# New slots for the even tile's gate projection and its sigmoid in the steady-state recurrence loop (TensorE and ScalarE programs)

A Trainium2 kernel in raw Bass, reviewed for correctness before it was run.

## The reference

~~~python
import numpy as np
import jax
import jax.numpy as jnp
def _softmax(x, axis=-1):
    return jax.nn.softmax(x, axis=axis)
def _gelu(x):
    return jax.nn.gelu(x, approximate=True)
def _silu(x):
    return jax.nn.silu(x)
def _sigmoid(x):
    return jax.nn.sigmoid(x)
def _layernorm(x, axis=-1, eps=1e-05):
    m = jnp.mean(x, axis=axis, keepdims=True)
    v = jnp.var(x, axis=axis, keepdims=True)
    return (x - m) / jnp.sqrt(v + eps)
def _scatter_add(tgt, idx, src, axis=0):
    return tgt.at[idx].add(src)
def _segment_sum(src, seg, n):
    return jax.ops.segment_sum(src, seg, n)
kernel_name = 'mk_decoder_postln_d1_seqx_r4_a7d312'
def setup_inputs(seed: int=0):
    np.random.seed(seed)
    _w = jnp.asarray
    def _rec_inputs():
        import jax
        import jax.numpy as jnp
        _rk = jax.random.key(seed)
        x = 7.22e-05 + 1 * jax.random.normal(jax.random.fold_in(_rk, 1), (16, 128, 256), jnp.float32)
        _lenS = 128 - jax.random.randint(jax.random.fold_in(_rk, 7), (16,), 0, max(1, 128 // 4) + 1, jnp.int32)
        _lenS2 = 128 - jax.random.randint(jax.random.fold_in(_rk, 8), (16,), 0, max(1, 128 // 4) + 1, jnp.int32)
        _ctx_1024P = jax.random.normal(jax.random.fold_in(_rk, 11), (16, 16, 256), jnp.float32)
        _ctx_1024c = jax.random.dirichlet(jax.random.fold_in(_rk, 511), 0.3 * jnp.ones((16,), jnp.float32), (16, 128))
        _ctx_1024t = jnp.einsum('bsk,bkd->bsd', _ctx_1024c, _ctx_1024P)
        _ctx_1024t = _ctx_1024t * jax.lax.rsqrt(jnp.mean(jnp.square(_ctx_1024t)) + 1e-12) * 0.953939
        ctx_1024 = 4.13588e-05 + 0.999923 * (_ctx_1024t + 0.3 * jax.random.normal(jax.random.fold_in(_rk, 611), (16, 128, 256), jnp.float32))
        return (x, ctx_1024)
    x, ctx_1024 = _rec_inputs()
    def _L0_attn_setup():
        import jax, jax.numpy as jnp
        import numpy as np
        DIM, SSM, RNN = (256, 64, 128)
        key = jax.random.key(seed)
        ks = jax.random.split(key, 16)
        s = 0.02
        B, N = (8, 512)
        return {'x': jax.random.normal(ks[0], (B, N, DIM), jnp.float32), 'A': jax.random.normal(ks[1], (SSM, SSM), jnp.float32) * s, 'Bw': jax.random.normal(ks[2], (SSM, DIM), jnp.float32) * s, 'Bb': jnp.zeros((SSM,), jnp.float32), 'Cw': jax.random.normal(ks[3], (DIM, SSM), jnp.float32) * s, 'Cb': jnp.zeros((DIM,), jnp.float32), 'Dw': jax.random.normal(ks[4], (DIM, DIM), jnp.float32) * s, 'Db': jnp.zeros((DIM,), jnp.float32), 'W_ih': jax.random.normal(ks[5], (3 * RNN, DIM), jnp.float32) * s, 'b_ih': jnp.zeros((3 * RNN,), jnp.float32), 'W_hh': jax.random.normal(ks[6], (3 * RNN, RNN), jnp.float32) * s, 'b_hh': jnp.zeros((3 * RNN,), jnp.float32), 'proj_w': jax.random.normal(ks[7], (DIM, RNN), jnp.float32) * s, 'proj_b': jnp.zeros((DIM,), jnp.float32), 'gate_w': jax.random.normal(ks[8], (2, DIM), jnp.float32) * s, 'gate_b': jnp.zeros((2,), jnp.float32)}
    _L0_attn_all = _L0_attn_setup()
    _L0_attn_in = {k: v for k, v in _L0_attn_all.items() if k in ('A', 'Bw', 'Bb', 'Cw', 'Cb', 'Dw', 'Db', 'W_ih', 'b_ih', 'W_hh', 'b_hh', 'proj_w', 'proj_b', 'gate_w', 'gate_b')}
    del _L0_attn_all
    def _L0_xattn_setup():
        import jax, jax.numpy as jnp
        import numpy as np
        THETA = 10000.0
        SCALE_BASE = 512.0
        GAMMA = 0.96875
        def _dup_interleave(x):
            return jnp.repeat(x, 2, axis=-1)
        def _xpos(x, offset, inverse_scale):
            L, d = (x.shape[-2], x.shape[-1])
            half = d // 2
            base = (jnp.arange(0, d, 2, dtype=x.dtype) + 0.4 * d) / (1.4 * d)
            pos = jnp.arange(offset, offset + L, dtype=x.dtype)
            scale = base[None, :] ** (pos[:, None] / SCALE_BASE)
            freqs = 1.0 / THETA ** (jnp.arange(half, dtype=x.dtype) / half)
            sin_in = pos[:, None] * freqs[None, :]
            if inverse_scale:
                scale = 1.0 / scale
            sin = _dup_interleave(jnp.sin(sin_in) * scale)
            cos = _dup_interleave(jnp.cos(sin_in) * scale)
            rot = jnp.stack((-x[..., 1::2], x[..., ::2]), axis=-1).reshape(x.shape)
            return x * cos + rot * sin
        def _decay_mask(L, gamma, dtype):
            u = jnp.arange(L, dtype=dtype)[:, None]
            v = jnp.arange(L, dtype=dtype)[None, :]
            return jnp.where(u >= v, gamma ** (u - v), jnp.zeros((), dtype))
        key = jax.random.key(seed)
        ks = jax.random.split(key, 6)
        B, L, E = (2, 1024, 256)
        query = jax.random.normal(ks[0], (B, L, E), jnp.float32)
        k_in = jax.random.normal(ks[1], (B, L, E), jnp.float32)
        value = jax.random.normal(ks[2], (B, L, E), jnp.float32)
        s = 1.0 / np.sqrt(E)
        Wq = jax.random.normal(ks[3], (E, E), jnp.float32) * s
        Wk = jax.random.normal(ks[4], (E, E), jnp.float32) * s
        Wv = jax.random.normal(ks[5], (E, E), jnp.float32) * s
        return {'query': query, 'key': k_in, 'value': value, 'Wq': Wq, 'Wk': Wk, 'Wv': Wv}
    _L0_xattn_all = _L0_xattn_setup()
    _L0_xattn_in = {k: v for k, v in _L0_xattn_all.items() if k in ('Wq', 'Wk', 'Wv')}
    del _L0_xattn_all
    def _L0_ffn_setup():
        import jax, jax.numpy as jnp
        import numpy as np
        D_MODEL = 256
        FF = 1024
        E = 8
        TOP_K = 2
        CAP_FACTOR = 1.25
        B, T = (4, 512)
        def _moe_forward(x, gate_w, gate_b, w1, b1, w2, b2):
            Bb, Tt, d = x.shape
            S = Bb * Tt
            C = int(CAP_FACTOR * S / E)
            xf = x.reshape(S, d)
            logits = xf @ gate_w + gate_b
            probs = jax.nn.softmax(logits, axis=1)
            topk_p, topk_i = jax.lax.top_k(probs, TOP_K)
            topk_pn = topk_p / jnp.sum(topk_p, axis=1, keepdims=True)
            rows = jnp.arange(S)
            w_te = jnp.zeros((S, E), xf.dtype).at[rows[:, None], topk_i].set(topk_pn)
            mask = jnp.zeros((S, E), bool).at[rows[:, None], topk_i].set(True)
            rank = jnp.cumsum(mask.astype(jnp.int32), axis=0)
            slot = jnp.where(mask & (rank <= C), rank - 1, C)
            e_grid = jnp.broadcast_to(jnp.arange(E), (S, E))
            t_grid = jnp.broadcast_to(rows[:, None], (S, E))
            buf = jnp.full((E, C + 1), S, jnp.int32).at[e_grid, slot].set(t_grid)
            idx = buf[:, :C]
            valid = idx < S
            x_pad = jnp.concatenate([xf, jnp.zeros((1, d), xf.dtype)], axis=0)
            xin = x_pad[idx]
            h = jax.nn.relu(jnp.einsum('ecd,edh->ech', xin, w1) + b1[:, None, :])
            out = jnp.einsum('ech,ehd->ecd', h, w2) + b2[:, None, :]
            w_pad = jnp.concatenate([w_te, jnp.zeros((1, E), xf.dtype)], axis=0)
            tok_w = w_pad[idx, jnp.arange(E)[:, None]]
            out = out * jnp.where(valid, tok_w, 0.0)[:, :, None]
            final = jnp.zeros((S + 1, d), xf.dtype).at[idx.reshape(-1)].add(out.reshape(-1, d))[:S]
            return final.reshape(Bb, Tt, d)
        key = jax.random.key(seed)
        ks = jax.random.split(key, 7)
        s = 0.02
        return {'x': jax.random.normal(ks[0], (B, T, D_MODEL), jnp.float32), 'gate_w': jax.random.normal(ks[1], (D_MODEL, E), jnp.float32) * s, 'gate_b': jnp.zeros((E,), jnp.float32), 'w1': jax.random.normal(ks[2], (E, D_MODEL, FF), jnp.float32) * s, 'b1': jnp.zeros((E, FF), jnp.float32), 'w2': jax.random.normal(ks[3], (E, FF, D_MODEL), jnp.float32) * s, 'b2': jnp.zeros((E, D_MODEL), jnp.float32)}
    _L0_ffn_all = _L0_ffn_setup()
    _L0_ffn_in = {k: v for k, v in _L0_ffn_all.items() if k in ('gate_w', 'gate_b', 'w1', 'b1', 'w2', 'b2')}
    del _L0_ffn_all
    return {'x': x, 'ctx_1024': ctx_1024, 'L0_attn_A': _L0_attn_in['A'], 'L0_attn_Bw': _L0_attn_in['Bw'], 'L0_attn_Bb': _L0_attn_in['Bb'], 'L0_attn_Cw': _L0_attn_in['Cw'], 'L0_attn_Cb': _L0_attn_in['Cb'], 'L0_attn_Dw': _L0_attn_in['Dw'], 'L0_attn_Db': _L0_attn_in['Db'], 'L0_attn_W_ih': _L0_attn_in['W_ih'], 'L0_attn_b_ih': _L0_attn_in['b_ih'], 'L0_attn_W_hh': _L0_attn_in['W_hh'], 'L0_attn_b_hh': _L0_attn_in['b_hh'], 'L0_attn_proj_w': _L0_attn_in['proj_w'], 'L0_attn_proj_b': _L0_attn_in['proj_b'], 'L0_attn_gate_w': _L0_attn_in['gate_w'], 'L0_attn_gate_b': _L0_attn_in['gate_b'], 'L0_xattn_Wq': _L0_xattn_in['Wq'], 'L0_xattn_Wk': _L0_xattn_in['Wk'], 'L0_xattn_Wv': _L0_xattn_in['Wv'], 'L0_ffn_gate_w': _L0_ffn_in['gate_w'], 'L0_ffn_gate_b': _L0_ffn_in['gate_b'], 'L0_ffn_w1': _L0_ffn_in['w1'], 'L0_ffn_b1': _L0_ffn_in['b1'], 'L0_ffn_w2': _L0_ffn_in['w2'], 'L0_ffn_b2': _L0_ffn_in['b2']}
def reference(x, ctx_1024, L0_attn_A, L0_attn_Bw, L0_attn_Bb, L0_attn_Cw, L0_attn_Cb, L0_attn_Dw, L0_attn_Db, L0_attn_W_ih, L0_attn_b_ih, L0_attn_W_hh, L0_attn_b_hh, L0_attn_proj_w, L0_attn_proj_b, L0_attn_gate_w, L0_attn_gate_b, L0_xattn_Wq, L0_xattn_Wk, L0_xattn_Wv, L0_ffn_gate_w, L0_ffn_gate_b, L0_ffn_w1, L0_ffn_b1, L0_ffn_w2, L0_ffn_b2):
    import jax
    import jax.numpy as jnp
    def _L0_attn_ref(x, A, Bw, Bb, Cw, Cb, Dw, Db, W_ih, b_ih, W_hh, b_hh, proj_w, proj_b, gate_w, gate_b):
        import jax, jax.numpy as jnp
        import numpy as np
        DIM, SSM, RNN = (256, 64, 128)
        B, N, D = x.shape
        R = W_hh.shape[1]
        bx = jnp.einsum('bnd,sd->bns', x, Bw) + Bb
        dx = jnp.einsum('bnd,ed->bne', x, Dw) + Db
        gx = jax.nn.sigmoid(jnp.einsum('bnd,gd->bng', x, gate_w) + gate_b)
        ih = jnp.einsum('bnd,rd->bnr', x, W_ih) + b_ih
        bx_t = jnp.swapaxes(bx, 0, 1)
        dx_t = jnp.swapaxes(dx, 0, 1)
        gx_t = jnp.swapaxes(gx, 0, 1)
        ih_t = jnp.swapaxes(ih, 0, 1)
        h_ssm0 = jnp.zeros((B, A.shape[0]), x.dtype)
        h_rnn0 = jnp.zeros((B, R), x.dtype)
        def step(carry, inp):
            h_ssm, h_rnn = carry
            bxt, dxt, gxt, iht = inp
            h_ssm = jax.nn.silu(h_ssm @ A.T + bxt)
            y_ssm = h_ssm @ Cw.T + Cb + dxt
            hh = h_rnn @ W_hh.T + b_hh
            i_r, i_z, i_n = jnp.split(iht, 3, axis=-1)
            h_r, h_z, h_n = jnp.split(hh, 3, axis=-1)
            r = jax.nn.sigmoid(i_r + h_r)
            z = jax.nn.sigmoid(i_z + h_z)
            n = jnp.tanh(i_n + r * h_n)
            h_rnn = (1.0 - z) * n + z * h_rnn
            y_rnn = h_rnn @ proj_w.T + proj_b
            fused = gxt[:, :1] * y_ssm + gxt[:, 1:2] * y_rnn
            return ((h_ssm, h_rnn), fused)
        _, out = jax.lax.scan(step, (h_ssm0, h_rnn0), (bx_t, dx_t, gx_t, ih_t))
        return jnp.swapaxes(out, 0, 1)
    def _L0_xattn_ref(query, key, value, Wq, Wk, Wv):
        import jax, jax.numpy as jnp
        import numpy as np
        THETA = 10000.0
        SCALE_BASE = 512.0
        GAMMA = 0.96875
        def _dup_interleave(x):
            return jnp.repeat(x, 2, axis=-1)
        def _xpos(x, offset, inverse_scale):
            L, d = (x.shape[-2], x.shape[-1])
            half = d // 2
            base = (jnp.arange(0, d, 2, dtype=x.dtype) + 0.4 * d) / (1.4 * d)
            pos = jnp.arange(offset, offset + L, dtype=x.dtype)
            scale = base[None, :] ** (pos[:, None] / SCALE_BASE)
            freqs = 1.0 / THETA ** (jnp.arange(half, dtype=x.dtype) / half)
            sin_in = pos[:, None] * freqs[None, :]
            if inverse_scale:
                scale = 1.0 / scale
            sin = _dup_interleave(jnp.sin(sin_in) * scale)
            cos = _dup_interleave(jnp.cos(sin_in) * scale)
            rot = jnp.stack((-x[..., 1::2], x[..., ::2]), axis=-1).reshape(x.shape)
            return x * cos + rot * sin
        def _decay_mask(L, gamma, dtype):
            u = jnp.arange(L, dtype=dtype)[:, None]
            v = jnp.arange(L, dtype=dtype)[None, :]
            return jnp.where(u >= v, gamma ** (u - v), jnp.zeros((), dtype))
        q = jnp.einsum('ble,de->bld', query, Wq)
        k = jnp.einsum('ble,de->bld', key, Wk)
        v = jnp.einsum('ble,de->bld', value, Wv)
        q = _xpos(q, 0, False)
        k = _xpos(k, 0, True)
        L = q.shape[-2]
        mask = _decay_mask(L, jnp.asarray(GAMMA, q.dtype), q.dtype)
        retention = jnp.einsum('bqd,bkd->bqk', q, k) * mask[None, :, :]
        out = jnp.einsum('bqk,bkv->bqv', retention, v)
        return out
    def _L0_ffn_ref(x, gate_w, gate_b, w1, b1, w2, b2):
        import jax, jax.numpy as jnp
        import numpy as np
        D_MODEL = 256
        FF = 1024
        E = 8
        TOP_K = 2
        CAP_FACTOR = 1.25
        B, T = (4, 512)
        def _moe_forward(x, gate_w, gate_b, w1, b1, w2, b2):
            Bb, Tt, d = x.shape
            S = Bb * Tt
            C = int(CAP_FACTOR * S / E)
            xf = x.reshape(S, d)
            logits = xf @ gate_w + gate_b
            probs = jax.nn.softmax(logits, axis=1)
            topk_p, topk_i = jax.lax.top_k(probs, TOP_K)
            topk_pn = topk_p / jnp.sum(topk_p, axis=1, keepdims=True)
            rows = jnp.arange(S)
            w_te = jnp.zeros((S, E), xf.dtype).at[rows[:, None], topk_i].set(topk_pn)
            mask = jnp.zeros((S, E), bool).at[rows[:, None], topk_i].set(True)
            rank = jnp.cumsum(mask.astype(jnp.int32), axis=0)
            slot = jnp.where(mask & (rank <= C), rank - 1, C)
            e_grid = jnp.broadcast_to(jnp.arange(E), (S, E))
            t_grid = jnp.broadcast_to(rows[:, None], (S, E))
            buf = jnp.full((E, C + 1), S, jnp.int32).at[e_grid, slot].set(t_grid)
            idx = buf[:, :C]
            valid = idx < S
            x_pad = jnp.concatenate([xf, jnp.zeros((1, d), xf.dtype)], axis=0)
            xin = x_pad[idx]
            h = jax.nn.relu(jnp.einsum('ecd,edh->ech', xin, w1) + b1[:, None, :])
            out = jnp.einsum('ech,ehd->ecd', h, w2) + b2[:, None, :]
            w_pad = jnp.concatenate([w_te, jnp.zeros((1, E), xf.dtype)], axis=0)
            tok_w = w_pad[idx, jnp.arange(E)[:, None]]
            out = out * jnp.where(valid, tok_w, 0.0)[:, :, None]
            final = jnp.zeros((S + 1, d), xf.dtype).at[idx.reshape(-1)].add(out.reshape(-1, d))[:S]
            return final.reshape(Bb, Tt, d)
        return _moe_forward(x, gate_w, gate_b, w1, b1, w2, b2)
    x = _layernorm(x + _L0_attn_ref(x, L0_attn_A, L0_attn_Bw, L0_attn_Bb, L0_attn_Cw, L0_attn_Cb, L0_attn_Dw, L0_attn_Db, L0_attn_W_ih, L0_attn_b_ih, L0_attn_W_hh, L0_attn_b_hh, L0_attn_proj_w, L0_attn_proj_b, L0_attn_gate_w, L0_attn_gate_b), axis=-1)
    x = _layernorm(x + _L0_xattn_ref(x, ctx_1024, ctx_1024, L0_xattn_Wq, L0_xattn_Wk, L0_xattn_Wv), axis=-1)
    x = _layernorm(x + _L0_ffn_ref(x, L0_ffn_gate_w, L0_ffn_gate_b, L0_ffn_w1, L0_ffn_b1, L0_ffn_w2, L0_ffn_b2), axis=-1)
    return x
_drawn_inputs = setup_inputs
def setup_inputs(seed=0):
    import zlib
    import numpy as np
    out = dict(_drawn_inputs(seed))
    spreads = {'L0_attn_Bb': (0.0, 0.716),
     'L0_attn_Cb': (0.0, 0.1),
     'L0_attn_Db': (0.0, 0.1),
     'L0_attn_b_ih': (0.0, 0.406),
     'L0_attn_b_hh': (0.0, 0.757),
     'L0_attn_proj_b': (0.0, 0.1),
     'L0_attn_gate_b': (0.0, 0.739),
     'L0_ffn_gate_b': (0.0, 0.1),
     'L0_ffn_b1': (0.0, 0.321),
     'L0_ffn_b2': (0.0, 0.1)}
    factors = {'L0_attn_A': 8.0, 'L0_attn_Bw': 2.976, 'L0_attn_Cw': 2.896, 'L0_attn_W_hh': 8.0}
    for name, (base, spread) in spreads.items():
        noise = np.random.default_rng([zlib.crc32(name.encode()), seed]).standard_normal(out[name].shape)
        drawn = base * np.exp(spread * noise) if base else spread * noise
        out[name] = jnp.asarray(drawn.astype(out[name].dtype))
    for name, factor in factors.items():
        out[name] = (out[name] * factor).astype(out[name].dtype)
    return out
~~~

## The kernel before

This version failed with a data race:

~~~text
PsumBankConflict: PSUM bank conflict (core 0): Activation READ(bank0) and the earlier PE WRITE(bank0) both use PSUM bank 0, partitions 0-31, and nothing orders them: the earlier instruction is PE instruction #646 and engine Activation is only synchronized with PE instructions through #640. Two engines may not access one 2048-byte PSUM bank within the same 32-partition quadrant at the same time, reads included and whether or not their bytes overlap (here partitions 0-127 on PE and 0-127 on Activation): the bank is one single-ported RAM per partition and the hardware does not arbitrate. On trn2 the NEFF runs to completion and NRT reports TRAINIUM_NC_ERROR_TYPE_PSUM_COLLISION (NRT_EXEC_COMPLETED_WITH_ERR, code 1004), a colliding read can return corrupted data and a colliding Activation or DVE write is mostly dropped; measured for every pairing of a PE write, an Activation read or write and a DVE read or write in one block, clean across quadrants and across banks. Order the two with a semaphore wait, or put them on different banks. (neuron-cc's scheduler fences such pairs, in a pass concourse does not run; Tile serializes the accesses to each PSUM bank.)
Prior Instruction I-2422 :  PE Matmult wait:S[xfin0]>=R[PE_tmp_2419] out=[dt.float32@bank0_set+384:[[512, 128], [1, 2]]] in=[dt.float32@gw_set:[[4, 128], [1, 2]], dt.float32@xfin_t0_set:[[256, 128], [1, 128]]] start_tensor_calc=True stop_tensor_calc=False tile_size=(128, 128) tile_position=(0, 0) 
[cut]
~~~

Parts that the change does not touch are left out, as marked.

~~~python
from contextlib import ExitStack
import concourse.bass as bass
from concourse import mybir
F32 = mybir.dt.float32
U32 = mybir.dt.uint32
F16 = mybir.dt.float16
BF16 = mybir.dt.bfloat16
ALU = mybir.AluOpType
ACT = mybir.ActivationFunctionType
AX = mybir.AxisListType
B, N, D = 16, 128, 256
SSM, RNN = 64, 128
FF, E = 1024, 8
S = B * N
CAP = int(1.25 * S / E)
CT = -(-CAP // 128)
P = 128
ST = P // B
TILES = S // P
CH = 2 * ST
CHUNKS = N // CH
HD = D // P
FK = FF // P
EPS = 1e-5
Q_UP, K_UP, V_UP = 2.0 ** 7, 2.0 ** 12, 2.0 ** 12
W_UP = 2.0 ** 11
W_TOP = 2.0 ** 7
TINY = 1e-24
PAIRS = ((0, 0), (1, 0), (0, 1))
V_FIRST = (1, 3, 9, 11)
V_EARLY = len(V_FIRST)
V_SLOTS = (2, 4, 6, 7, 10, 11)
PIECES = ("k0", "k1", "k2", "k3", "k4", "k5", "v0", "v1", "k6", "v2", "k7", "v3", "v4", "v5", "v6", "v7")
HI_STEP = (1, 1, 2, 2, 3, 3, 4, 5, 5, 6, 8, 8, 9, 10, 12, 13)
LO_STEP = (2, 3, 4, 5, 6, 6, 7, 7, 8, 8, 11, 11, 11, 13, 13, 14)
RET_DOWN = 2.0 ** -8
PE_WARM = 9
CC = {}
# ... lines 39 to 44 left out
CW = _at
def mk_decoder_kernel(nc, xtok, xT, ctxT, consts, AbE, BwT, CwE, DwT, W_ihT, b_rows, bsel, iota, W_hhT, projT,
                      gateT, gate_b, WqT, WkT, WvT, rgwT, rgb, w1, b1, w2, b2, out):
    x2_d = nc.dram_tensor("x2_d", (S, D), F32, kind="Internal").ap()
    ybuf = nc.dram_tensor("ybuf", (2 * S, D), F32, kind="Internal").ap()
    with ExitStack() as ctx:
        def sb(name, shape, dt=F32):
            return ctx.enter_context(nc.sbuf_tensor(name, shape, dt))
        def sem(name):
            return ctx.enter_context(nc.semaphore(name))
# ... lines 55 to 211 left out
        bank = [ctx.enter_context(nc.psum_tensor(f"bank{i}", [P, 512], F32)) for i in range(8)]
        RZ = bank[0:2]
        NS = bank[2:4]
        FB = bank[4]
        QB = bank[5]
        TB = bank[6]
        SC = bank[7]
        NW = 2 * ST * B
# ... lines 220 to 402 left out
            for j in range(2):
                w = slice(j * TILES, (j + 1) * TILES)
                pool.wait_ge(q["hi1_ready"], j + 1)
                pool.tensor_tensor(hit[:, w, :], hi1[:, w, :], con("tok").unsqueeze(2).to_broadcast([P, TILES, E * CT]),
                                   ALU.mult).then_inc(q["hit_ready"], 1)
            def norms(e):
                pool.wait_ge(q["wnrm_ready"], 2 * e + 2)
                pool.tensor_tensor(winv[e % 2][:], wnrm[e % 2][:], mhalf[:, 0:2], ALU.pow).then_inc(q["winv_ready"], 1)
            norms(0)
            pool.wait_ge(q["x2_st"], 16 * CHUNKS)
            pool.wait_ge(q["gix_ready"], 1)
            def slots(e):
                for c in range(CT):
                    yield c, min(P, CAP - c * P), slice(e * CT + c, e * CT + c + 1)
            def gather(e):
                if e >= 2:
                    pool.wait_ge(q["xtr_ready"], e - 1)
                for c, m, col in slots(e):
                    pool.indirect_dma_start(
                        xe[e % 2][0:m, c, :], None, x2_d[:, :], bass.IndirectOffsetOnAxis(ap=gix[0:m, col], axis=0),
                        bounds_check=S - 1, oob_is_err=False).then_inc(q[f"xe{e % 2}"], 16)
            def scatter(e):
                pool.wait_ge(q["yt_ready"], 2 * e + 2)
                for c, m, col in slots(e):
                    pool.indirect_dma_start(
                        ybuf[:, :], bass.IndirectOffsetOnAxis(ap=six[0:m, col], axis=0), yt[e % 2][0:m, c, :], None,
                        bounds_check=2 * S - 1, oob_is_err=False).then_inc(q[f"yst{e % 2}"], 16)
            gather(0)
            gather(1)
            pool.wait_ge(q["gix_ready"], 2)
            pool.wait_ge(q["zrow"], 16 * 8)
            for e in range(E):
                if e + 1 < E:
                    norms(e + 1)
                if e + 2 < E:
                    gather(e + 2)
                if e >= 1:
                    scatter(e - 1)
            scatter(E - 1)
            def first_choice(c):
                pool.wait_ge(q["c_w"], c + 1)
                if c >= 2:
                    pool.wait_ge(q["c_b"], 2 * c - 3)
                pool.tensor_tensor(ca[2 * c % 4], yg[c][:, 0, :], x2[:, 2 * c, :], ALU.add).then_inc(q["c_even"], 1)
            def rstd_3(c):
                pool.wait_ge(q["var3"], c + 1)
                pool.tensor_tensor(ng3[:, c, :], zero[:, 0:2], mv3[:, c, :, 0], ALU.subtract).then_inc(q["neg3"], 1)
                pool.tensor_tensor(ve3[:], mv3[:, c, :, 1], epst[:, 0:2], ALU.add).then_inc(q["eps3"], 1)
                pool.wait_ge(q["eps3"], c + 1)
                pool.tensor_tensor(rs3[:, c, :], ve3[:], mhalf[:, 0:2], ALU.pow).then_inc(q["pow3"], 1)
                pool.wait_ge(q["neg3"], c + 1)
                pool.wait_ge(q["pow3"], c + 1)
                pool.tensor_tensor(nm3[:, c, :], ng3[:, c, :], rs3[:, c, :], ALU.mult).then_inc(q["rstd3"], 1)
            first_choice(0)
            for c in range(CHUNKS):
                if c + 1 < CHUNKS:
                    first_choice(c + 1)
                rstd_3(c)
        @block.scalar
        def _(act):
            def rec(g, j, s):
                t = CH * g + ST * j + s
                act.wait_ge(q["rz_ready"], t + 1)
                nc.scalar.activation(od(rzb[:]), RZ[j][:, s * 2 * B:(s + 1) * 2 * B], ACT.Sigmoid).then_inc(q["r_ready"], 1)
                nc.scalar.activation(sgb[:], RZ[j][0:SSM, NW + s * B:NW + (s + 1) * B], ACT.Sigmoid).then_inc(q["sg_ready"], 1)
                act.wait_ge(q["npre_ready"], t + 1)
                nc.scalar.activation(od(nb[:]), od(ub[:]), ACT.Tanh).then_inc(q["n_ready"], 1)
            def gates(n, j):
                act.wait_ge(q["gate_ready"], n + 1)
                for i in range(2):
                    nc.scalar.activation(gxs[:, i:i + 1], RZ[j][:, 3 * P + i:3 * P + i + 1], ACT.Sigmoid, bias=gb[:, i:i + 1]).then_inc(q["gx_ready"], 1)
            def x1T_copy(c, h):
                act.wait_ge(q["x1tr_ready"], c + 1)
                nc.scalar.copy(x1T[:, h, :], TB[:, h * 256:(h + 1) * 256]).then_inc(q["x1T_ready"], 1)
            def x1R_copy(c, first=False):
                act.wait_ge(q["x1T_ready"], 2 * c + 2)
                if not first:
                    act.wait_ge(q["res_ready"], 2 * c)
                nc.scalar.copy(x1R[:], x1T[:]).then_inc(q["x1R_ready"], 1)
            def q_high(c, h):
                act.wait_ge(q["qr_ready"], 2 * c + h + 1)
                nc.scalar.copy(qp[0][:, h, :], qr[:, h, :]).then_inc(q["qh_ready"], 1)
            def norm_1(g):
                act.wait_ge(q["shift1"], g - 1)
                nc.scalar.activation(x1[0][:], s1b[:], ACT.Identity, bias=nm1[:], scale=rs1[:]).then_inc(q["x1_ready"], 1)
            def norm_2(c, j):
                if j == 0:
                    act.wait_ge(q["shift2"], c + 1)
                else:
                    act.wait_ge(q["lg_ready"], 2 * c + 2)
                nc.scalar.activation(x2[:, bass.ds(2 * c + j, 1), :].rearrange("p o (h d) -> p (o h) d", h=HD), halves((QB, SC)[j]), ACT.Identity,
                                     bias=nm2[:, j:j + 1], scale=rs2[:, j:j + 1]).then_inc(q["x2_ready"], 1)
            def ret_high(c):
                act.wait_ge(q["ret_ready"], c + 1)
                nc.scalar.copy(rp[0][:], ret[:]).then_inc(q["rh_ready"], 1)
            def w_square(i):
                if i == 0:
                    act.wait_ge(q["w_k"], 16)
                    act.wait_ge(q["w_v"], 16)
                    act.wait_ge(q["w_att"], 16)
                    act.wait_ge(q["csqs"], HD * B)
                else:
                    act.wait_ge(q["wsqs"], i)
                nc.scalar.activation(wsq, (wq, wk, wv)[i][:], ACT.Square, accum_out=sq[:, i:i + 1]).then_inc(q["wsqs"], 1)
            def v_out(b):
                act.wait_ge(q["v_mm"], b + 1)
                nc.scalar.copy(vt[:, b, :], v_bank(b)[:, 0:D]).then_inc(q["v_copy"], 1)
            def c_square(b):
                act.wait_ge(q[f"ctx_load{b // 4}"], 16)
                for h in range(HD):
                    if b > 0:
                        act.wait_ge(q["csqs"], 2 * b - 1 + h)
                    nc.scalar.activation(tm[:, h, 0:N], ctxb[:, h, b * N:(b + 1) * N], ACT.Square,
                                         accum_out=sq[:, 3 + h * B + b:4 + h * B + b]).then_inc(q["csqs"], 1)
            def high(piece):
                i = int(piece[1:])
                if piece[0] == "k":
                    act.wait_ge(q["k_rot"], i + 1)
                    dst, src, k = kp[0][:, i % 2, bass.ts(i // 2, 512)], kT[:, i % 2, bass.ts(i // 2, 512)], 1
                else:
                    act.wait_ge(q["v_copy"], 2 * i + 2)
                    dst, src, k = vp[0][:, 2 * i:2 * i + 2, :], vt[:, 2 * i:2 * i + 2, :], 2
                nc.scalar.activation(dst, src, ACT.Copy, scale=scl[:, k:k + 1]).then_inc(q["kv_hi"], 1)
            def iteration(g):
                for s in range(CH):
                    rec(g, s // ST, s % ST)
                    if s == 1:
                        gates(2 * g - 1, 1)
                    if s == 2:
                        norm_1(g)
                    if s == 5:
                        x1T_copy(g - 1, 0)
                    if s == 6:
                        ret_high(g - 2)
                        x1T_copy(g - 1, 1)
                    if s == 10:
                        gates(2 * g, 0)
                    if s in (11, 12):
                        q_high(g - 1, s - 11)
                    if s == 13:
                        x1R_copy(g - 1)
                    if s in (14, 15):
                        norm_2(g - 2, s - 14)
            def early(g, A):
                for s in range(CH):
                    rec(g, s // ST, s % ST)
                    if A and s == 1:
                        gates(2 * g - 1, 1)
                    if A and s == 7:
                        x1T_copy(g - 1, 0)
                        x1T_copy(g - 1, 1)
                    if A and s == 11:
                        x1R_copy(g - 1, True)
                    if s == 13:
                        gates(2 * g, 0)
                    if A and s == 14:
                        q_high(g - 1, 0)
                        q_high(g - 1, 1)
                    if not A:
                        if s in V_FIRST:
                            v_out(V_FIRST.index(s))
                        if 2 <= s < 10:
                            c_square(2 * s - 4)
                            c_square(2 * s - 3)
                        if 10 <= s < 13:
                            w_square(s - 10)
                    else:
                        if s in V_SLOTS:
                            for b in range(2):
                                v_out(V_EARLY + 2 * V_SLOTS.index(s) + b)
                        if s == 1:
                            act.wait_ge(q["scl_done"], 1)
                        for n, piece in enumerate(PIECES):
                            if HI_STEP[n] == s:
                                high(piece)
            act.dma_start(wih[:], W_ihT.rearrange("(h p) r -> p h r", p=P)).then_inc(q["w_in"], 16)
            act.dma_start(bst[:], bsel).then_inc(q["w_sel"], 16)
            act.dma_start(whh[:], W_hhT).then_inc(q["w_hh"], 16)
            act.wait_ge(q["init_v"], INIT_V)
            act.wait_ge(q["init_p"], INIT_P)
            nc.scalar.activation(warm[:], epst[:, 0:1], ACT.Sigmoid)
            early(0, False)
            early(1, True)
            with act.Fori(2, CHUNKS) as g:
                iteration(g)
            gates(TILES - 1, 1)
            ret_high(CHUNKS - 2)
            x1T_copy(CHUNKS - 1, 0)
            x1T_copy(CHUNKS - 1, 1)
            def squares(e, j, i):
                for p in range(4):
                    if p % 2 == 0:
                        act.wait_ge(q[f"w{p // 2 + 1}l{j}"], 16 * i + 16)
                    src = quarter(w1t[j], w2t[j], p)
                    if p > 1 or not (isinstance(e, int) and e == 0):
                        act.wait_ge(q["wsq_ready"], 5 * e + max(p - 1, 0))
                    nc.scalar.activation(wjunk[p % 2].rearrange("p (a b) -> p a b", a=src.shape[1]), src, ACT.Square,
                                         accum_out=wsum2[j][:, p // 2, p % 2:p % 2 + 1]).then_inc(q["wsq_ready"], 1)
                act.wait_ge(q["wsq_ready"], 5 * e + 3)
                nc.scalar.activation(wjunk[0][:, 0:FK], b1t[:, bass.ds(e * FK, FK)], ACT.Square,
                                     accum_out=wsum2[j][:, 0, 2:3]).then_inc(q["wsq_ready"], 1)
            def w_high(e, j, p):
                if p == 0:
                    act.wait_ge(q["wscl_ready"], 4 * e + 1)
                nc.scalar.activation(quarter(w1p[j][0], w2p[j][0], p), quarter(w1t[j], w2t[j], p), ACT.Copy,
                                     scale=wscl[j][:, p // 2:p // 2 + 1]).then_inc(q["w_hi"], 1)
            def exponentials(part, a, b):
                act.wait_ge(q["rt"], RT_EXP[part])
                nc.scalar.activation(pe_[:, a:b, :], pe_[:, a:b, :], ACT.Exp).then_inc(q["ract"], 1)
            exponentials(0, 0, TILES - 4)
            q_high(CHUNKS - 1, 0)
            q_high(CHUNKS - 1, 1)
            x1R_copy(CHUNKS - 1)
            ret_high(CHUNKS - 1)
            act.wait_ge(q["w_late"], 80)
            squares(0, 0, 0)
            exponentials(1, TILES - 4, TILES)
            squares(1, 1, 0)
            def rows_high(e, j):
                act.wait_ge(q["xtr_ready"], e + 1)
                for h in range(HD):
                    nc.scalar.copy(xp[j][0][:, h, :], bank[h][:, 0:CAP]).then_inc(q["xhi_ready"], 1)
            def hidden(e, j, f):
                act.wait_ge(q["h_mm"], FK * e + f + 1)
                if f == 0:
                    act.wait_ge(q["wscl_ready"], 4 * e + 4)
                if f >= 4:
                    act.wait_ge(q["h_lo"], FK * e + f - 3)
                nc.scalar.activation(h32[:, f % 4, :], bank[2 + f % 4][:, 0:CAP], ACT.Relu,
                                     bias=b1s[j][:, f:f + 1]).then_inc(q["h32_ready"], 1)
            def expert(i, j):
                e = 2 * i + j
                last = isinstance(e, int) and e == E - 1
                for f in range(FK):
                    hidden(e, j, f)
                    if f == 5 and not last:
                        rows_high(e + 1, 1 - j)
                    if f >= 6 and not last:
                        w_high(e + 1, 1 - j, f - 6)
                if not last:
                    w_high(e + 1, 1 - j, 2)
                    w_high(e + 1, 1 - j, 3)
                if not (isinstance(e, int) and e >= E - 2):
                    squares(e + 2, j, i + 1)
                act.wait_ge(q["y_mm"], e + 1)
                for h in range(HD):
                    nc.scalar.activation(yT[:, h, :], bank[6 + h][:, 0:CAP], ACT.Identity, scale=wund[j][:],
                                         bias=b2t[:, bass.ds(e * HD + h, 1)]).then_inc(q["yT_ready"], 1)
            for p in range(4):
                w_high(0, 0, p)
            rows_high(0, 0)
            with act.Fori(0, E // 2 - 1) as i:
                for j in range(2):
                    expert(i, j)
            expert(E // 2 - 1, 0)
            expert(E // 2 - 1, 1)
            def weighted(c):
                act.wait_ge(q[f"yl{c}"], 32)
                nc.scalar.activation(yg[c][:, 0, :], yg[c][:, 0, :], ACT.Copy, scale=wt[:, 0, 2 * c:2 * c + 1]).then_inc(q["c_w"], 1)
            weighted(0)
            weighted(1)
            for c in range(CHUNKS):
                if c + 2 < CHUNKS:
                    weighted(c + 2)
                act.wait_ge(q["rstd3"], c + 1)
                if c >= 3:
                    act.wait_ge(q[f"ost{c % 3}"], 16 * (c // 3))
                for i in range(2):
                    last = nc.scalar.activation(ot[c % 3][:, i, :], cb[(2 * c + i) % 4], ACT.Identity,
                                                bias=nm3[:, c, i:i + 1], scale=rs3[:, c, i:i + 1])
                last.then_inc(q["o_ready"], 1)
        @block.tensor
        def _(pe):
# ... lines 676 to 694 left out
            def in_b(j):
                in_half(j, 1).then_inc(q["in_done"], 1)
            def rec(g, j, s, first=False):
                t = CH * g + ST * j + s
                pj, ps = prev(j, s)
                q4 = RZ[j][:].rearrange("p (c x) -> p c x", x=P)[:, s // 4:4:3 - s // 4, :]
                rz = [q4[:, :, s % 4 * 32 + i * 16:s % 4 * 32 + (i + 1) * 16] for i in range(2)]
                hn = NS[j][:].rearrange("p (c s b two) -> p c s b two", c=2, b=B, two=2)[:, :, s, :, 0]
                def parts(i, h, n):
                    for k in range(n):
                        last = mm((rz + [hn])[i], whp[k][:, i * RNN:(i + 1) * RNN], twice(h), False, False)
                    return last
                if first:
                    pe.wait_ge(q["h2_done"], 1)
                    pe.wait_ge(q["hs_done"], 1)
                    mm(RZ[j][0:SSM, NW:NW + B], at_w[:], hsb[pj][:, ps * B:(ps + 1) * B], False, False)
                    mm(RZ[j][:, 3 * P:3 * P + 16], ones16[:], no[:, 0:16], False, False).then_inc(q["rz_ready"], 1)
                    mm(NS[j][:, NW:NW + 16], ones16[:], no[:, 0:16], False, False).then_inc(q["ns_ready"], 1)
                    return
                pe.wait_ge(q["hs_done"], t + 1)
                mm(RZ[j][0:SSM, NW + s * B:NW + (s + 1) * B], at_w[:], hsb[pj][:, ps * B:(ps + 1) * B], False, False)
                pe.wait_ge(q["h1_done"], t + 1)
                parts(0, od(h1[:]), 2)
                parts(1, od(h1[:]), 2)
                parts(2, od(h1[:]), 2)
                pe.wait_ge(q["h2_done"], t + 1)
                parts(0, h2[:], 1)
                parts(1, h2[:], 1).then_inc(q["rz_ready"], 1)
                parts(2, h2[:], 1).then_inc(q["ns_ready"], 1)
            def fin_a(n, j):
                pe.wait_ge(q[f"xfin{j}"], 16 * ((n - j) // 2 + 1) if isinstance(n, int) else 8 * n + (16 - 8 * j))
                if not isinstance(n, int) or n >= 1:
                    pe.wait_ge(q["fuse_b"], n)
                mm(FB[:, 0:D], hsb[j][:], cwe[:], True, False)
                mm(FB[:, 0:D], xfin_t[j][:, 0, :], dw[:, 0, :], False, False)
            def gate(n, j, h):
                if h == 0:
                    pe.wait_ge(q[f"xfin{j}"], 16 * ((n - j) // 2 + 1) if isinstance(n, int) else 8 * n + (16 - 8 * j))
                last = mm(RZ[j][:, 3 * P:3 * P + 2], xfin_t[j][:, h, :], gw[:, h, :], h == 0, h == 1)
                if h == 1:
                    last.then_inc(q["gate_ready"], 1)
            def gates(n, j):
                for h in range(HD):
                    gate(n, j, h)
            def fin_b(n, j):
                mm(FB[:, 0:D], xfin_t[j][:, 1, :], dw[:, 1, :], False, True)
                mm(FB[:, D:2 * D], ones16[:], bzq[:, RNN:RNN + D], False, False)
                mm(FB[:, D:2 * D], od(hist[j][:]), pw[:], False, True).then_inc(q["fin_ready"], 1)
            def x1_tr(c):
                pe.wait_ge(q["x1_ready"], 2 * c + 2)
                for j in range(2):
                    for h in range(HD):
                        last = mm(TB[:, h * 256 + j * P:h * 256 + (j + 1) * P], x1[j][:, h * P:(h + 1) * P], con("perm"))
                last.then_inc(q["x1tr_ready"], 1)
            def q_proj(c, o):
                if o == 0:
                    pe.wait_ge(q["x1T_ready"], 2 * c + 2)
                for h in range(HD):
                    last = mm((TB, FB)[o][:, 0:256], wq[:, h, o * P:(o + 1) * P], x1T[:, h, :], h == 0, h == 1)
                last.then_inc(q["q_ready"], 1)
            def scores(c, part, drain=False):
                bk = NS[0] if drain else SC
                if part == 0 and not drain:
                    pe.wait_ge(q["x2_ready"], 2 * c + 1)
                    pe.wait_ge(q["lg_ready"], 2 * c + 1)
                if part == 0:
                    pe.wait_ge(q["ql_ready"], 2 * c + 2)
                for b in range(part * B // 2, (part + 1) * B // 2):
                    for i, (x, y, h) in enumerate((x, y, h) for x, y in PAIRS for h in range(HD)):
                        last = mm(bk[:].rearrange("p (c x) -> p c x", c=2)[:, :, b * CH:(b + 1) * CH], kp[x][:, h, b * N:(b + 1) * N],
                                  twice(of_batch(qp[y][:, h, :], b)), i == 0, i == 5)
                if part == 1:
                    last.then_inc(q["sc_ready"], 1)
            def mix(c, part, drain=False):
                bk = (NS[1], RZ[1]) if drain else (QB, SC)
                if part == 0:
                    pe.wait_ge(q["rl_ready"], c + 1)
                for b in range(part * B // 2, (part + 1) * B // 2):
                    for h in range(HD):
                        for i, (x, y) in enumerate(PAIRS):
                            last = mm(bk[h][:].rearrange("p (c j b t) -> p c j b t", c=2, j=2, b=B)[:, :, :, b, :],
                                      vp[x][:, b, h * P:(h + 1) * P], twice(rp[y][:, b, :]), i == 0, i == 2)
                if part == 1:
                    last.then_inc(q["pv_ready"], 1)
            def back(c):
                for h in range(HD):
                    pe.wait_ge(q["res_ready"], 2 * c + 1 + h)
                    for j, bk in enumerate((QB, SC)):
                        last = mm(bk[:, h * P:h * P + P + E], sT[:, h, j * P:(j + 1) * P], rgi[:, h, :], h == 0, h == 1)
                last.then_inc(q["back_ready"], 1)
            def k_mm(u):
                i, o = u // 2, u % 2
                pe.wait_ge(q[f"ctx_load{i}"], 16)
                if i >= 1:
                    pe.wait_ge(q["k_mul"], 4 * i - 2 + 2 * o)
                for h in range(HD):
                    last = mm((QB, SC)[o][:], wk[:, h, o * P:(o + 1) * P], ctxb[:, h, bass.ts(i, 512)], h == 0, h == 1)
                last.then_inc(q["k_mm"], 1)
            def v_mm(b):
                if b == V_EARLY:
                    pe.wait_ge(q["k_mul"], 14)
                elif b == V_EARLY + 1:
                    pe.wait_ge(q["k_mul"], 16)
                elif b > 0:
                    pe.wait_ge(q["v_copy"], b if b < V_EARLY else b - 1)
                for h in range(HD):
                    last = mm(v_bank(b)[:, 0:D], ctxb[:, h, b * N:(b + 1) * N], wv[:, h, :], h == 0, h == 1)
                last.then_inc(q["v_mm"], 1)
            def sums():
                pe.wait_ge(q["wsqs"], 3)
                pe.wait_ge(q["csqs"], HD * B)
                pe.wait_ge(q["w_late"], 80)
                pe.wait_ge(q["v_copy"], V_EARLY)
                mm(TB[:, 64:67], ones[:], sq[:, 0:3])
                for h in range(HD):
                    mm(TB[:, 96:96 + B], ones[:], sq[:, 3 + h * B:3 + (h + 1) * B], h == 0, h == 1)
                for h in range(HD):
                    last = mm(TB[:, 72:72 + E], ones[:], rgw[:, h, :], h == 0, h == 1)
                last.then_inc(q["nsum"], 1)
            def iteration(g, has_next):
                for s in range(CH):
                    rec(g, s // ST, s % ST)
                    if s == 0:
                        fin_a(2 * g - 1, 1)
                        gates(2 * g - 1, 1)
                    if s == 1:
                        fin_b(2 * g - 1, 1)
                    if s in (2, 3):
                        scores(g - 2, s - 2)
                    if s == 4:
                        in_a(2 * g + 1, 1)
                    if s == 5:
                        x1_tr(g - 1)
                    if s == 6:
                        in_b(1)
                    if s in (6, 7):
                        gate(2 * g, 0, s - 6)
                    if s in (7, 8):
                        q_proj(g - 1, s - 7)
                    if s in (9, 10):
                        mix(g - 2, s - 9)
                    if s == 11:
                        pe.wait_ge(q["qmul_ready"], 2 * g)
                        fin_a(2 * g, 0)
                    if s == 12:
                        back(g - 2)
                    if s == 13:
                        fin_b(2 * g, 0)
                    if has_next and s == 14:
                        in_a(2 * g + 2, 0)
                    if has_next and s == 15:
                        in_b(0)
            def early(g, A):
                for s in range(CH):
                    rec(g, s // ST, s % ST, not A and s == 0)
                    if not A and s == 0:
                        pe.wait_ge(q["wsplit"], 2)
                    if A and s == 0:
                        fin_a(2 * g - 1, 1)
                        gates(2 * g - 1, 1)
                    if A and s == 1:
                        pe.wait_ge(q["gcent"], 1)
                        pe.wait_ge(q["nrm_done"], 1)
                        fin_b(2 * g - 1, 1)
                    if s == 3:
                        in_a(2 * g + 1, 1)
                    if s == 5:
                        in_b(1)
                    if A and s == 6:
                        x1_tr(g - 1)
                    if A and s in (8, 9):
                        q_proj(g - 1, s - 8)
                    if s == 12:
                        if not A:
                            pe.wait_ge(q["w_fin"], 16 * 5)
                            pe.wait_ge(q["pw_ready"], 1)
                        else:
                            pe.wait_ge(q["qmul_ready"], 2 * g)
                        fin_a(2 * g, 0)
                        gates(2 * g, 0)
                    if s == 13:
                        fin_b(2 * g, 0)
                    if s == 14:
                        in_a(2 * g + 2, 0)
                    if s == 15:
                        in_b(0)
                    if not A:
                        if s == 0:
                            pe.wait_ge(q["w_k"], 16)
                        if s == 1:
                            pe.wait_ge(q["w_v"], 16)
                        if s % 2 == 0:
                            k_mm(s // 2)
                        if s in V_FIRST:
                            v_mm(V_FIRST.index(s))
                        if s == 15:
                            sums()
                    else:
                        if s in V_SLOTS:
                            for b in range(2):
                                v_mm(V_EARLY + 2 * V_SLOTS.index(s) + b)
                        if s == 15:
                            pe.wait_ge(q["kv_lo"], 16)
            no = zero[:].bitcast(F16)[0:3 * 32, :]
            pe.wait_ge(q["pz_ready"], 2)
            for i in range(PE_WARM):
                mm(SC[:], ones16[:], no)
            for bk in RZ + NS:
                mm(bk[:], ones16[:], no)
            pe.wait_ge(q["xin0"], 16)
            pe.wait_ge(q["w_in"], 32)
            in_half(0, 0)
            in_b(0)
            pe.wait_ge(q["bsplit"], 4)
            pe.wait_ge(q["w_sel"], 32)
            pe.wait_ge(q["init_v"], INIT_V)
            pe.wait_ge(q["init_p"], INIT_P)
            in_bias(0, False)
            early(0, False)
            early(1, True)
            with pe.Fori(2, CHUNKS - 1) as g:
                iteration(g, True)
            iteration(CHUNKS - 1, False)
            c = CHUNKS - 1
            pe.wait_ge(q["hs_done"], N + 1)
            pe.wait_ge(q["h2_done"], N + 1)
            fin_a(TILES - 1, 1)
            gates(TILES - 1, 1)
            fin_b(TILES - 1, 1)
            scores(c - 1, 0)
            scores(c - 1, 1)
            pe.wait_ge(q["qmul_ready"], 2 * c)
            x1_tr(c)
            mix(c - 1, 0)
            q_proj(c, 0)
            q_proj(c, 1)
            mix(c - 1, 1)
            scores(c, 0, True)
            scores(c, 1, True)
            back(c - 1)
            mix(c, 0, True)
            mix(c, 1, True)
            pe.wait_ge(q["x2_ready"], 2 * c + 1)
            back(c)
            pe.wait_ge(q["rt"], RT_CUM)
            flat = [x[:].rearrange("p e k -> p (e k)") for x in (pre, msk, suf)]
            for i, name in enumerate(("le", "diag", "lt")):
                last = mm(bank[0][:, 0:E * TILES], con(name), flat[i], i == 0, i == 2)
            last.then_inc(q["rmm"], 1)
            def norms(e, j, bk=1):
                pe.wait_ge(q["wsq_ready"], 5 * e + 5)
                mm(bank[bk][:, 384:390], ones[:], wsum2[j][:].rearrange("p w k -> p (w k)")).then_inc(q["wnsum"], 1)
            norms(0, 0, 6)
            ps = bank[1]
            for n in range(2 * TILES):
                if n % TILES == 0:
                    pe.wait_ge(q["hit_ready"], n // TILES + 1)
                if n % 8 == 0:
                    pe.wait_ge(q["ix_ready"], n // 8 + 1)
                mm(ps[:, 0:E * CT], lo1[:, n, :], hit[:, n, :], n == 0, False)
                if n >= TILES:
                    last = mm(ps[:, 64:64 + E * CT], lo1[:, n, :], hi1[:, n, :], False, n == 2 * TILES - 1)
            last.then_inc(q["imm"], 1)
            def rows_T(e, j, i, free=True):
                pe.wait_ge(q[f"xe{j}"], 16 * CT * (i + 1))
                if free:
                    pe.wait_ge(q["yt_ready"], 2 * e - 4)
                if not (isinstance(e, int) and e == 0):
                    pe.wait_ge(q["wnrm_ready"], 2 * e + 1)
                for c in range(CT):
                    m = min(P, CAP - c * P)
                    for h in range(HD):
                        last = nc.tensor.transpose(bank[h][:, c * P:c * P + m], xe[j][0:m, c, h * P:(h + 1) * P], ident[0:m, 0:m])
                last.then_inc(q["xtr_ready"], 1)
            def hidden(e, j, f):
# ... lines 970 to 1026 left out
        def _(dve):
# ... lines 1028 to 1339 left out
            R = bank[0][:, 0:E * TILES].rearrange("p (e k) -> p e k", k=TILES)
# ... lines 1341 to 1463 left out
INIT_V, INIT_P = 8, 3
RT_EXP = (2, 9)
RT_CUM = 19
def _constants():
# ... lines 1468 to 1489 left out
    put("slot0", np.tile(np.repeat(np.arange(E) * CT * P - 1.0, TILES), (P, 1)))
    put("keep", np.tile(np.tile((np.arange(TILES) > 0).astype(f), E), (P, 1)))
    put("iota", np.tile(np.arange(E, dtype=f), (P, 1)))
# ... lines 1493 to 1504 left out
def kernel(**inputs):
# ... lines 1506 to 1514 left out
    arrays = {
# ... lines 1516 to 1526 left out
        "iota": np.tile(np.concatenate([np.arange(P), np.arange(E * CT) * P]).astype(np.float16), (P, 1)),
# ... lines 1528 to 1543 left out
    for name, v in arrays.items():
        v = np.ascontiguousarray(v)
        feeds[f"in_{name}"] = v
        args.append(nc.dram_tensor(f"in_{name}", v.shape, mybir.dt.from_np(v.dtype), kind="ExternalInput").ap())
    args.append(nc.dram_tensor("out_tok", (S, D), F32, kind="ExternalOutput").ap())
# ... lines 1549 to 1553 left out
~~~

## The change

The steady-state loop spreads side work over the sixteen recurrence steps of a chunk. The even tile's gate projection uses spare columns of `RZ[0]`, the bank that also carries the reset and update pre-activations of steps 0 to 7. The change issues the two gate matmuls after steps 8 and 11, when the recurrence has moved to `RZ[1]`, and has ScalarE apply the gate sigmoid after step 12. Both still come before the next tile's input projection refills `RZ[0]` at step 14.

~~~diff
--- before.py
+++ after.py
@@ -534,9 +534,9 @@
                         x1T_copy(g - 1, 0)
                     if s == 6:
                         ret_high(g - 2)
                         x1T_copy(g - 1, 1)
-                    if s == 10:
+                    if s == 12:
                         gates(2 * g, 0)
                     if s in (11, 12):
                         q_high(g - 1, s - 11)
                     if s == 13:
@@ -826,12 +826,12 @@
                     if s == 5:
                         x1_tr(g - 1)
                     if s == 6:
                         in_b(1)
-                    if s in (6, 7):
-                        gate(2 * g, 0, s - 6)
                     if s in (7, 8):
                         q_proj(g - 1, s - 7)
+                    if s in (8, 11):
+                        gate(2 * g, 0, s // 11)
                     if s in (9, 10):
                         mix(g - 2, s - 9)
                     if s == 11:
                         pe.wait_ge(q["qmul_ready"], 2 * g)
~~~

## The check

The check is the build for the chip, then a run in the instruction-level simulator with its race detector on. The run must end, and the outputs must be finite and agree with the reference within bounds. The ways it can end:

A. it passes
B. a data race: two accesses to the same memory (SBUF, PSUM or DRAM) that nothing orders, a PSUM bank conflict among them
C. a semaphore race: a wait that different increments can meet, or an increment or clear that is not ordered with a wait and can change what the wait sees
D. deadlock or hang: instructions wait on each other for ever, whether the build finds the cycle, the simulator stops, or the run times out
E. NaN or inf turns up in an output or on the way
F. wrong values: finite, but they differ from the reference by more than the check allows
G. a read of memory that was never written or still holds another tile's data, or an access out of bounds
H. the build refuses the kernel: no space, an operand or instruction that the hardware rules do not allow, or a check of the builder such as low-precision accumulation
I. the chip stops the program with an error

## The review, before the run

Here `ST = 8` and `CH = 16`, so `rec` uses `RZ[0]` (bank 0) for s = 0..7 and `RZ[1]` for s = 8..15. The reported conflict was `gate(2*g, 0, 0)`, issued after `rec` at s = 6, against ScalarE's reads of bank 0 in the same step.

**Bank 0, gate writes against recurrence reads.**
- The first gate matmul now follows PE's `rec(g, 1, 0)`, with t = 16g+8. That call waits `hs_done`, `h1_done` and `h2_done` at t+1, so step 7 is complete.
- Step 7's `r_ready` and `sg_ready` reads of `RZ[0]` feed those values. Any VectorE read of the SSM columns must precede its `hs_done`.
- Steps 8 to 15 read only `RZ[1]`, so the second matmul at s = 11 meets no reader either.

**Accumulation bits.**
- `gate` sets start at h = 0, which by the Trainium skill's PSUM page clears the written-bits of the whole 2 KiB bank in the quadrants written.
- In the old slot, step 7's `rec` into `RZ[0]` with start False would then have overwritten the preloaded input projection.
- In the new slot all eight steps on that bank are finished.
- Between s = 8 and s = 11 PE writes `RZ[1]`, `NS[1]`, FB, QB and SC. Nothing touches bank 0 between the two halves of the gate group.
- The duplicate columns of `rec` overlap columns 384 and 385 at s = 0 and 4. Those writes come before the gate's start, which overwrites them.

**Gate read against refill.**
- ScalarE runs `gates(2*g, 0)` after its step 12 and waits `gate_ready` at 2g+1. PE supplies that at s = 11, before its `qmul_ready` wait.
- The next PE write of bank 0 is `in_a(2*g + 2, 0)`, after `rec` at s = 14.
- That `rec` needs step 13's state, whose activations follow the gate sigmoids in ScalarE order. The chain is ACT step 12, gates, ACT step 13, DVE, PE step 14.
- VectorE's recurrence work at s = 12 reads banks 1 and 3, not bank 0.

**Counts.**
- `s // 11` gives 0 at s = 8 and 1 at s = 11, so each h is issued once per trip.
- `gate_ready` still rises once per tile, in the order 2g-1 then 2g. `gx_ready` rises by two per tile.
- PE covers g = 2..6 in `Fori` and 7 statically. ScalarE covers 2..7.
- The `xfin0` wait is 16(g+1) in both the register form (8·2g+16) and the integer form.

**Deadlock.**
- PE's s = 11 gate needs nothing from ScalarE beyond step 10 and the `xfin0` load.
- The fused output also needs `fin_ready`, raised by `fin_b` at s = 13. A VectorE consumer of `gxs` that waits on it therefore sits late enough for a sigmoid at step 12.
- The early chunks run the same sigmoid at s = 13, which is later still.

**Buffers reused.**
- `xfin_t[0]`: `fin_b` at s = 13 still reads the tile after the gate does, so a reload fenced on `fin_ready` also covers the gate.
- `gxs`: it is now rewritten two steps later than before, which only widens the gap to the previous tile's reader.

**Other banks.**
- TB: `x1_tr` at s = 5, copies fenced by `x1tr_ready`, then `q_proj` waits `x1T_ready` 2g. The `qmul_ready` wait protects TB's and FB's next writes.
- FB: `fin_a` also waits `fuse_b`.
- QB and SC waits are unchanged.

**Numerics and shapes.** Operands, start and stop flags, and dtypes are unchanged. Only issue positions move.

**Least trusted place.** The left-out VectorE program and `in_a` deserve the least trust. A gate-dependent operation before VectorE's step 12, not fenced by `fin_ready`, would hang. The earlier run also stopped at the first loop trip's s = 6, so the rest of that trip and everything after it is not shown to have been exercised. An unrelated conflict there remains possible, but no visible line points to one.

Chances: A 80%, B 9%, C 1%, D 3%, E 1%, F 4%, G 1%, H 0.5%, I 0.5%.

Forecast: A.

## The result

The version failed with a data race.

~~~text
PsumBankConflict: PSUM bank conflict (core 0): PE WRITE(bank7) and the earlier DVE READ(bank7) both use PSUM bank 7, partitions 0-31, and nothing orders them: the earlier instruction is DVE instruction #412 and engine PE is only synchronized with DVE instructions through #411. Two engines may not access one 2048-byte PSUM bank within the same 32-partition quadrant at the same time, reads included and whether or not their bytes overlap (here partitions 0-127 on DVE and 0-127 on PE): the bank is one single-ported RAM per partition and the hardware does not arbitrate. On trn2 the NEFF runs to completion and NRT reports TRAINIUM_NC_ERROR_TYPE_PSUM_COLLISION (NRT_EXEC_COMPLETED_WITH_ERR, code 1004), a colliding read can return corrupted data and a colliding Activation or DVE write is mostly dropped; measured for every pairing of a PE write, an Activation read or write and a DVE read or write in one block, clean across quadrants and across banks. Order the two with a semaphore wait, or put them on different banks. (neuron-cc's scheduler fences such pairs, in a pass concourse does not run; Tile serializes the accesses to each PSUM bank.)
Prior Instruction I-5388 : DVE TensorScalarPtr out=[dt.float32@sT_set+256:[[512, 128], [1, 256]]] in=[dt.float32@bank7_set:[[512, 128], [1, 256]], dt.float32@und_set+2:[[3, 128], [1, 1]], dt.float32@x1R_set+256:[[512, 128], [1, 256]]] op0=AluOpType.mult reverse0=False op1=AluOpType.add reverse1=False apply_transpose=False is_tensor_scalar_addr=False is_scalar_tensor_tensor=True is_tensor_tensor_scan=False negate_second_output=False  update:S[res_ready]++1
Current Instruction I-2623 :  PE Matmult out=[dt.float32@bank7_set:[[512, 128], [1, 136]]] in=[dt.float32@rgi_set:[[272, 128], [1, 136]], dt.float32@sT_set+128:[[512, 128], [1, 128]]] start_tensor_calc=True stop_tensor_calc=False tile_size=(128, 128) tile_position=(0, 0) 
~~~

## The repair

A later version passed the same check. Against the failing version:

~~~diff
--- before.py
+++ after.py
@@ -771,21 +771,22 @@
                     pe.wait_ge(q["rl_ready"], c + 1)
                 for b in range(part * B // 2, (part + 1) * B // 2):
                     for h in range(HD):
                         for i, (x, y) in enumerate(PAIRS):
                             last = mm(bk[h][:].rearrange("p (c j b t) -> p c j b t", c=2, j=2, b=B)[:, :, :, b, :],
                                       vp[x][:, b, h * P:(h + 1) * P], twice(rp[y][:, b, :]), i == 0, i == 2)
                 if part == 1:
                     last.then_inc(q["pv_ready"], 1)
             def back(c):
-                for h in range(HD):
-                    pe.wait_ge(q["res_ready"], 2 * c + 1 + h)
-                    for j, bk in enumerate((QB, SC)):
+                for j, bk in enumerate((QB, SC)):
+                    for h in range(HD):
+                        if j == 0:
+                            pe.wait_ge(q["res_ready"], 2 * c + 1 + h)
                         last = mm(bk[:, h * P:h * P + P + E], sT[:, h, j * P:(j + 1) * P], rgi[:, h, :], h == 0, h == 1)
                 last.then_inc(q["back_ready"], 1)
             def k_mm(u):
                 i, o = u // 2, u % 2
                 pe.wait_ge(q[f"ctx_load{i}"], 16)
                 if i >= 1:
                     pe.wait_ge(q["k_mul"], 4 * i - 2 + 2 * o)
                 for h in range(HD):
                     last = mm((QB, SC)[o][:], wk[:, h, o * P:(o + 1) * P], ctxb[:, h, bass.ts(i, 512)], h == 0, h == 1)
~~~

## Why

The fault is in `back`, which the change does not touch:

`for h in range(HD):`
`pe.wait_ge(q["res_ready"], 2 * c + 1 + h)`
`for j, bk in enumerate((QB, SC)):`

Before `back`, the two banks are split by feature half. Outside the drain, `mix` writes through `bk[h]` with `bk` equal to `(QB, SC)`, so half 0 lies in `QB` (bank 5) and half 1 in `SC` (bank 7). VectorE then forms the residual `sT[:, h, :]`, one instruction and one `res_ready` increment per half. The prior instruction in the message is the second of these. It reads 256 columns of `bank7_set`, takes `x1R_set+256`, writes `sT_set+256` and increments `res_ready`.

`back` leaves the same banks split by token tile: `j` picks the bank, and both halves `h` are written into each one, adding only in the eight columns 128 to 135 that they share. So with `h` outermost, the first pass writes both banks after a wait for only the first residual.

For chunk c the order is:
- PE waits `res_ready >= 2c+1`, which shows that the half 0 residual has finished reading `QB`.
- PE writes `QB` with h = 0, which is safe.
- PE writes `SC` with h = 0, j = 1. The half 1 residual, which raises `res_ready` to 2c+2, may still be reading `SC`.
- Only afterwards does PE wait for 2c+2.

The current instruction is that third step. It has `rgi_set` at offset 0 (h = 0), `sT_set+128` (h = 0, j = 1), `start_tensor_calc=True` and 136 columns of `bank7_set`. PE is synchronised through DVE #411 and the reader is #412, one later. The bytes overlap too: columns 0 to 135 are written while columns 0 to 255 are read. It is therefore also a write-after-read race on the data.

The repair makes `j` the outer loop. PE waits for 2c+1, writes `QB` h = 0, waits for 2c+2, writes `QB` h = 1, and only then writes `SC`. By then both residuals are complete, and PE issues in order, so the second bank needs no further wait. `if j == 0:` only drops waits that are already met.

Within each bank the order is still h = 0 with start, then h = 1, so accumulation is unchanged. The last matmul is still j = 1, h = 1, so `back_ready` means the same. The repair orders the read before the write, so it cures the race and does not merely silence the check. Waiting for 2c+2 before any matmul would order them too, but would delay the first `QB` matmul (not run).

The gate move is not the cause. The repair keeps it, and the repaired version passes, so the new gate slots are sound under this check. The conflict in `back` was already in the version before. That run stopped at the bank 0 conflict, whose instruction, a half 0 gate matmul, comes ahead of `back` in the loop body.

The evidence does not show that #411 is the half 0 residual, since the VectorE lines are left out.

## On a chip

Yes, if the two accesses overlap in time: the Trainium skill's PSUM page reports that a TensorE write against a VectorE read of one bank and quadrant raises a collision error with status 1004, and that colliding reads mostly return wrong data. By the code, the h = 0 matmul can also replace columns of `SC` that the half 1 residual has not yet read. How often the two would overlap on a chip is not shown.

## The review in hindsight

The review closed the place with "QB and SC waits are unchanged." It took unchanged as safe, although, as it noted itself, the earlier run had stopped at s = 6 of the first loop trip, ahead of `back`, which is issued at s = 12. It then wrote that a conflict further on was possible "but no visible line points to one." One did. In `back`, the wait for h = 0 is 2c+1 and the inner loop at once writes both `QB` and `SC`.

The printed `mix` puts half h in `bk[h]`, and `x1R_copy` waiting for `2 * c` shows two `res_ready` increments per chunk. Together these suggest that the second increment belongs to a reader of `SC` that the first wait does not cover. The VectorE lines that would confirm it are left out, but the printed ones were enough for a strong suspicion.

The conclusion about the gate move, to which the review gave most of its length, holds under this check: the repaired version keeps it and passes. B stood at 9%.

## What to carry to other kernels

When a fix removes the first fault a run reported, review what the machine executes next as if it were new: a run that stopped early proves nothing about lines it had not reached. Where a stage rewrites its source banks in another split, such as by feature half in and by token tile out, list for each write every reader of that bank and check that the wait value covers the last of them. A loop that waits once per input half and writes all output banks inside is suspect; making the bank the outer loop can put the waits where they are needed.
